# A change to a kernel

A Trainium2 kernel in Tile for eight cores. Each change is traced through the code before it is run; then its result is given, and at the end why.

## The inputs

From the reference program:

~~~python
kernel_name = 'mk_adj_preln_d2_adj_512_5e125e'
~~~

The reference program's inputs, by name, type and shape, before any split over the cores:

~~~text
x: bfloat16 [128, 128, 512]
adj: bfloat16 [128, 128, 128]
L0_gnn_W1: bfloat16 [1024, 512]
L0_gnn_b1: bfloat16 [1024]
L0_gnn_gamma: bfloat16 [1024]
L0_gnn_beta: bfloat16 [1024]
L0_gnn_W2: bfloat16 [512, 1024]
L0_gnn_b2: bfloat16 [512]
L1_gnn_W: bfloat16 [512, 1024]
~~~

## The kernel

This version passes the check below.

~~~python
from contextlib import ExitStack
import concourse.bass as bass
from concourse import mybir
from concourse.libnrt import get_dma_mask_from_physical, logical_to_physical_core_id
from concourse.masks import make_identity
BF = mybir.dt.bfloat16
F32 = mybir.dt.float32
ALU = mybir.AluOpType
ACTF = mybir.ActivationFunctionType
AX = mybir.AxisListType
ENG = mybir.EngineType
P = 128
NB = 16
NP = NB // 2
D = 512
DH = 1024
KD = D // P
KH = DH // P
NARMS = 256
ND = 12
def input_shard_spec():
    return {
        "x": (("core_a", "core_b", "hbm"), None, None),
        "adj": (("core_a", "core_b", "hbm"), None, None),
    }
def kernel(tc, ins, outs):
    with ExitStack() as es:
        _kernel(tc, ins, outs, es)
def _kernel(tc, ins, outs, es):
    nc = tc.nc
    x, adj = ins["x"], ins["adj"]
    W1, b1 = ins["L0_gnn_W1"], ins["L0_gnn_b1"]
    gamma, beta = ins["L0_gnn_gamma"], ins["L0_gnn_beta"]
    W2, b2, W = ins["L0_gnn_W2"], ins["L0_gnn_b2"], ins["L1_gnn_W"]
    out = outs[0]
    def pool(name, bufs, space=None):
        kw = {} if space is None else {"space": space}
        return es.enter_context(tc.tile_pool(name=name, bufs=bufs, **kw))
    PS = bass.MemoryType.PSUM
    const = pool("const", 1)
    landp = pool("land", 1)
    dramp = pool("landd", 1, bass.MemoryType.DRAM)
    sp_ = pool("setup", 1)
    gp = pool("gp", 2)
    bp = pool("bp", 3)
    sm = pool("small", 4)
    pab = pool("pab", 2, PS)
    pc = pool("pc", 1, PS)
    pst = pool("pst", 1, PS)
    pye = pool("pye", 2, PS)
    pd = pool("pd", 2, PS)
    land_s = landp.tile([P, NB - ND, 7, D], BF, name="land_s")
    land_d = dramp.tile([ND, 7, P, D], BF, name="land_d")
    bw2_d = dramp.tile([KD, P], F32, name="bw2_d")
    chunks = [(0, 2), (2, 2), (4, 4), (8, 8)]
    chunk_of = {b: ci for ci, (s, n) in enumerate(chunks) for b in range(s, s + n)}
    xs, adjs, wbs = [], [], []
    for ci, (s, n) in enumerate(chunks):
        xs.append(sp_.tile([P, n, D], BF, name=f"x{ci}"))
        adjs.append(sp_.tile([P, n, P], BF, name=f"adj{ci}"))
        wbs.append(sp_.tile([P, n, P], BF, name=f"wb{ci}"))
    def load_adj(ci, eng):
        s, n = chunks[ci]
        eng.dma_start(out=adjs[ci][:], in_=adj[s:s + n, :, :].rearrange("n c e -> c n e"))
    def load_wb(ci, eng):
        s, n = chunks[ci]
        eng.dma_start(out=wbs[ci][:], in_=adj[s:s + n, 0, :].partition_broadcast(P))
    def load_x(ci, eng):
        s, n = chunks[ci]
        eng.dma_start(out=xs[ci][:], in_=x[s:s + n, :, :].rearrange("n c d -> c n d"))
    w1t = const.tile([P, KD, DH], BF, name="w1t")
    w2t = const.tile([P, KH, D], BF, name="w2t")
    wt = const.tile([P, KH, D], BF, name="wt")
    vec = const.tile([24, P], BF, name="vec")
    b2b = const.tile([P, D], BF, name="b2b")
    load_adj(0, nc.sync)
    load_wb(0, nc.scalar)
    load_x(0, nc.sync)
    nc.sync.dma_start_transpose(out=w1t[:], in_=W1[:, :])
    nc.scalar.dma_start(out=vec[0:8, :], in_=b1[:].rearrange("(k p) -> k p", p=P))
    nc.scalar.dma_start(out=vec[8:16, :], in_=gamma[:].rearrange("(k p) -> k p", p=P))
    nc.scalar.dma_start(out=vec[16:24, :], in_=beta[:].rearrange("(k p) -> k p", p=P))
    load_adj(1, nc.sync)
    load_wb(1, nc.sync)
    load_x(1, nc.sync)
    nc.sync.dma_start_transpose(out=w2t[:], in_=W2[:, :])
    nc.sync.dma_start(out=b2b[:], in_=b2[:].partition_broadcast(P))
    ident = const.tile([P, P], BF, name="ident")
    make_identity(nc, ident[:])
    eps = const.tile([P, 1], F32, name="eps")
    nc.vector.memset(eps[:], 1e-5)
    ones = const.tile([P, P], BF, name="ones")
    nc.vector.memset(ones[:], 1.0)
    vcol = const.tile([P, 24], F32, name="vcol")
    gcol = const.tile([P, KH], F32, name="gcol")
    bcol = const.tile([P, KH], BF, name="bcol")
    gb = const.tile([P, KH, P], BF, name="gb")
    w2c = const.tile([P, KH, D], BF, name="w2c")
    wmean = const.tile([P, D], F32, name="wmean")
    bw2c = const.tile([P, KD], F32, name="bw2c")
    bw2 = const.tile([P, D], F32, name="bw2")
    def prep_vec():
        vps = pd.tile([P, 24], BF, tag="d", name="vps")
        nc.tensor.transpose(vps[:], vec[:], ident[0:24, 0:24])
        nc.vector.tensor_copy(vcol[:], vps[:])
        nc.vector.tensor_scalar(out=gcol[:], in0=vcol[:, 8:16], scalar1=1.0 / DH, scalar2=None, op0=ALU.mult)
        nc.vector.tensor_copy(bcol[:], vcol[:, 16:24])
        for k in range(KH):
            nc.gpsimd.tensor_scalar(out=gb[:, k, :], in0=ones[:], scalar1=gcol[:, k:k + 1], scalar2=None, op0=ALU.mult)
    def prep_w2():
        mps = pc.tile([P, D], F32, tag="c", name="mps")
        for k in range(KH):
            nc.tensor.matmul(mps[:], lhsT=gb[:, k, :], rhs=w2t[:, k, :], start=(k == 0), stop=(k == KH - 1))
        nc.scalar.copy(wmean[:], mps[:])
        bps = pst.tile([P, KD], F32, tag="s", name="bps")
        for o in range(KD):
            for k in range(KH):
                nc.tensor.matmul(bps[:, o:o + 1], lhsT=w2t[:, k, o * P:(o + 1) * P], rhs=bcol[:, k:k + 1],
                                 start=(k == 0), stop=(k == KH - 1))
        nc.scalar.copy(bw2c[:], bps[:])
        nc.scalar.dma_start(out=bw2_d[:, :].rearrange("o p -> p o"), in_=bw2c[:])
        nc.scalar.dma_start(out=bw2[:], in_=bw2_d[:, :].rearrange("o p -> (o p)").partition_broadcast(P))
        for k in range(KH):
            nc.vector.scalar_tensor_tensor(out=w2c[:, k, :], in0=w2t[:, k, :], scalar=vcol[:, 8 + k:9 + k], in1=wmean[:],
                                           op0=ALU.mult, op1=ALU.subtract)
    st = {}
    def setup(ci):
        s, n = chunks[ci]
        at, wb = adjs[ci], wbs[ci]
        fast = ci == 0
        e2 = nc.vector if ci < 2 else nc.gpsimd
        T = lambda nm, dt=BF: sp_.tile([P, n, P], dt, name=f"{nm}{ci}")
        H = T("H")
        nc.vector.tensor_scalar(out=H[:], in0=at[:], scalar1=0.0, scalar2=None, op0=ALU.not_equal)
        Hw = T("Hw")
        e2.tensor_tensor(out=Hw[:], in0=H[:], in1=wb[:], op=ALU.mult)
        dn = sp_.tile([P, 2 * n], F32, name=f"dn{ci}")
        nc.vector.tensor_reduce(out=dn[:, 0:n], in_=Hw[:], axis=AX.X, op=ALU.add)
        nc.vector.tensor_reduce(out=dn[:, n:], in_=at[:], axis=AX.X, op=ALU.add)
        dpos = sp_.tile([P, n], F32, name=f"dpos{ci}")
        nc.vector.tensor_scalar(out=dpos[:], in0=dn[:, 0:n], scalar1=0.0, scalar2=None, op0=ALU.is_gt)
        nc.vector.tensor_scalar(out=dn[:, 0:n], in0=dn[:, 0:n], scalar1=1e-30, scalar2=None, op0=ALU.max)
        nc.vector.tensor_scalar(out=dn[:, n:], in0=dn[:, n:], scalar1=1e-6, scalar2=None, op0=ALU.max)
        nc.vector.reciprocal(dn[:], dn[:])
        nc.vector.tensor_tensor(out=dn[:, 0:n], in0=dn[:, 0:n], in1=dpos[:], op=ALU.mult)
        HD, an = T("HD"), T("an")
        for b in range(n):
            e2.tensor_scalar(out=HD[:, b, :], in0=H[:, b, :], scalar1=dn[:, b:b + 1], scalar2=None, op0=ALU.mult)
        for b in range(n):
            e2.tensor_scalar(out=an[:, b, :], in0=at[:, b, :], scalar1=dn[:, n + b:n + b + 1], scalar2=None, op0=ALU.mult)
        HT, HDT = T("HT"), T("HDT")
        IA = sp_.tile([P, 2, n, P], BF, name=f"IA{ci}")
        for b in range(n):
            nc.gpsimd.tensor_copy(IA[:, 0, b, :], ident[:])
        if fast:
            hps = pd.tile([P, 3, n, P], BF, tag="d", name="hps")
            for b in range(n):
                nc.tensor.transpose(hps[:, 0, b, :], H[:, b, :], ident[:])
            for b in range(n):
                nc.tensor.transpose(hps[:, 1, b, :], HD[:, b, :], ident[:])
            for b in range(n):
                nc.tensor.transpose(hps[:, 2, b, :], an[:, b, :], ident[:])
            nc.scalar.copy(HT[:], hps[:, 0, :, :])
            nc.scalar.copy(IA[:, 1, :, :], hps[:, 2, :, :])
            hdt_src = lambda b: hps[:, 1, b, :]
        else:
            nc.sync.dma_start_transpose(out=HT[:], in_=H[:].rearrange("p n e -> p (n e)"))
            hd_t = T("hdt")
            nc.sync.dma_start_transpose(out=hd_t[:], in_=HD[:].rearrange("p n e -> p (n e)"))
            nc.sync.dma_start_transpose(out=IA[:, 1, :, :], in_=an[:].rearrange("p n e -> p (n e)"))
            hdt_src = lambda b: hd_t[:, b, :]
        be = sp_.tile([P, n], F32, name=f"be{ci}")
        nc.vector.tensor_reduce(out=be[:], in_=HT[:], axis=AX.X, op=ALU.add)
        bpos = sp_.tile([P, n], F32, name=f"bpos{ci}")
        nc.vector.tensor_scalar(out=bpos[:], in0=be[:], scalar1=0.0, scalar2=None, op0=ALU.is_gt)
        nc.vector.tensor_scalar(out=be[:], in0=be[:], scalar1=1.0, scalar2=None, op0=ALU.max)
        nc.vector.reciprocal(be[:], be[:])
        nc.vector.tensor_tensor(out=be[:], in0=be[:], in1=bpos[:], op=ALU.mult)
        for b in range(n):
            (nc.vector if fast else e2).tensor_scalar(out=HDT[:, b, :], in0=hdt_src(b), scalar1=be[:, b:b + 1], scalar2=None, op0=ALU.mult)
        st["c", ci] = (HT, HDT, IA)
    def ln_small(mv, n, tag):
        sd = sm.tile([P, n], F32, tag=f"sd{tag}", name="sd")
        nc.scalar.activation(sd[:], mv[:, :, 1], ACTF.Sqrt, bias=eps[:])
        rs = sm.tile([P, n], F32, tag=f"rs{tag}", name="rs")
        nc.vector.reciprocal(rs[:], sd[:])
        nm = sm.tile([P, n], F32, tag=f"nm{tag}", name="nm")
        nc.vector.scalar_tensor_tensor(out=nm[:], in0=mv[:, :, 0], scalar=-1.0, in1=rs[:], op0=ALU.mult, op1=ALU.mult)
        return rs, nm
    def ln1(p):
        ci = chunk_of[2 * p]
        o = 2 * p - chunks[ci][0]
        xt = xs[ci]
        mv = sm.tile([P, 2, 2], F32, tag="mv1", name="mv1")
        for b in range(2):
            bs = sm.tile([P, 6], F32, tag="bs1", name="bs1")
            nc.vector.bn_stats(out=bs[:], in_=xt[:, o + b, :])
            nc.vector.bn_aggr(out=mv[:, b, :], in_=bs[:])
        rs, nm = ln_small(mv, 2, "a")
        h = gp.tile([P, 2, D], BF, tag="h", name="h")
        for b in range(2):
            nc.scalar.activation(h[:, b, :], xt[:, o + b, :], ACTF.Relu, bias=nm[:, b:b + 1], scale=rs[:, b:b + 1])
        t = gp.tile([P, 2, D], BF, tag="t", name="t", bufs=3)
        for b in range(2):
            nc.gpsimd.tensor_tensor(out=t[:, b, :], in0=xt[:, o + b, :], in1=b2b[:], op=ALU.add)
            nc.gpsimd.tensor_tensor(out=t[:, b, :], in0=t[:, b, :], in1=h[:, b, :], op=ALU.add)
        st["h", p], st["t", p] = h, t
    def stage_a(p):
        ci = chunk_of[2 * p]
        o = 2 * p - chunks[ci][0]
        HT, HDT, _ = st["c", ci]
        h = st["h", p]
        aps = pab.tile([P, 2, P], F32, tag="ab", name="aps")
        for b in range(2):
            nc.tensor.matmul(aps[:, b, :], lhsT=HT[:, o + b, :], rhs=HDT[:, o + b, :], start=True, stop=True)
        AT = gp.tile([P, 2, P], BF, tag="AT", name="AT", bufs=3)
        nc.scalar.copy(AT[:], aps[:])
        st["AT", p] = AT
        aht = gp.tile([P, KD, 2 * P], BF, tag="aht", name="aht")
        for k2 in range(KD // 2):
            ps = pab.tile([P, 2, 2, P], F32, tag="ab", name="psa")
            for kk in range(2):
                k = 2 * k2 + kk
                for b in range(2):
                    nc.tensor.matmul(ps[:, kk, b, :], lhsT=h[:, b, k * P:(k + 1) * P], rhs=AT[:, b, :], start=True, stop=True)
            (nc.scalar.copy if k2 else nc.vector.tensor_copy)(aht[:, 2 * k2:2 * k2 + 2, :], ps[:].rearrange("p k b c -> p k (b c)"))
        st["aht", p] = aht
    def stage_b(p, half):
        aht = st["aht", p]
        if half == 0:
            st["r", p] = gp.tile([P, 2, KH, 2 * P], BF, tag="r", name="r")
        r = st["r", p]
        for m2 in range(half * KH // 4, (half + 1) * KH // 4):
            ps = pab.tile([P, 2, 2 * P], F32, tag="ab", name="psb")
            for mm in range(2):
                m = 2 * m2 + mm
                for k in range(KD):
                    nc.tensor.matmul(ps[:, mm, :], lhsT=w1t[:, k, m * P:(m + 1) * P], rhs=aht[:, k, :], start=(k == 0), stop=(k == KD - 1))
            for mm in range(2):
                m = 2 * m2 + mm
                nc.scalar.activation(r[:, 0, m, :], ps[:, mm, :], ACTF.Relu, bias=vcol[:, m:m + 1])
        if half == 1:
            nc.vector.tensor_tensor(out=r[:, 1, :, :], in0=r[:, 0, :, :], in1=r[:, 0, :, :], op=ALU.mult)
            t4 = gp.tile([P, 2, 4, 2 * P], BF, tag="t4", name="t4", bufs=1)
            nc.vector.tensor_tensor(out=t4[:], in0=r[:, :, 0:4, :], in1=r[:, :, 4:8, :], op=ALU.add)
            t2 = gp.tile([P, 2, 2, 2 * P], BF, tag="t2", name="t2", bufs=1)
            nc.vector.tensor_tensor(out=t2[:], in0=t4[:, :, 0:2, :], in1=t4[:, :, 2:4, :], op=ALU.add)
            t1 = gp.tile([P, 2, 2 * P], BF, tag="t1", name="t1")
            nc.vector.tensor_tensor(out=t1[:], in0=t2[:, :, 0, :], in1=t2[:, :, 1, :], op=ALU.add)
            st["t1", p] = t1
    def stats(p):
        t1 = st["t1", p]
        sps = pst.tile([P, 2, 2], F32, tag="s", name="sps")
        for j in range(2):
            for b in range(2):
                nc.tensor.matmul(sps[:, j, b:b + 1], lhsT=t1[:, j, b * P:(b + 1) * P], rhs=ones[:, 0:1], start=True, stop=True)
        m = sm.tile([P, 2, 2], F32, tag="m", name="m")
        nc.vector.tensor_scalar(out=m[:], in0=sps[:], scalar1=1.0 / DH, scalar2=None, op0=ALU.mult)
        v = sm.tile([P, 2], F32, tag="v", name="v")
        nc.vector.tensor_tensor(out=v[:], in0=m[:, 0, :], in1=m[:, 0, :], op=ALU.mult)
        nc.vector.tensor_tensor(out=v[:], in0=m[:, 1, :], in1=v[:], op=ALU.subtract)
        nc.vector.tensor_scalar(out=v[:], in0=v[:], scalar1=0.0, scalar2=None, op0=ALU.max)
        sd = sm.tile([P, 2], F32, tag="sdc", name="sdc")
        nc.scalar.activation(sd[:], v[:], ACTF.Sqrt, bias=eps[:])
        rs = sm.tile([P, 2], F32, tag="rsc", name="rsc")
        nc.vector.reciprocal(rs[:], sd[:])
        st["rs", p] = rs
    def stage_c(i):
        p, b = divmod(i, 2)
        r = st["r", p]
        cps = pc.tile([P, D], F32, tag="c", name="cps")
        for k in range(KH):
            nc.tensor.matmul(cps[:], lhsT=r[:, 0, k, b * P:(b + 1) * P], rhs=w2c[:, k, :], start=(k == 0), stop=(k == KH - 1))
        if b == 0:
            stats(p)
        rs = st["rs", p]
        xw = bp.tile([P, D], BF, tag="xw", name="xw")
        nc.vector.scalar_tensor_tensor(out=xw[:], in0=cps[:], scalar=rs[:, b:b + 1], in1=bw2[:], op0=ALU.mult, op1=ALU.add)
        st["xw", i] = xw
    def stage_y(i):
        p, b = divmod(i, 2)
        AT, t, xw = st["AT", p], st["t", p], st["xw", i]
        yps = pye.tile([P, D], F32, tag="ye", name="yps")
        nc.tensor.matmul(yps[:], lhsT=AT[:, b, :], rhs=xw[:], start=True, stop=True)
        x1 = bp.tile([P, D], F32, tag="x1", name="x1")
        nc.vector.tensor_tensor(out=x1[:], in0=yps[:], in1=t[:, b, :], op=ALU.add)
        bs = sm.tile([P, 6], F32, tag="bs2", name="bs2")
        nc.vector.bn_stats(out=bs[:], in_=x1[:])
        mv = sm.tile([P, 1, 2], F32, tag="mv2", name="mv2")
        nc.vector.bn_aggr(out=mv[:, 0, :], in_=bs[:])
        rs, nm = ln_small(mv, 1, "b")
        h2 = bp.tile([P, D], BF, tag="h2", name="h2")
        nc.scalar.activation(h2[:], x1[:], ACTF.Relu, bias=nm[:], scale=rs[:])
        st["x1", i], st["h2", i] = x1, h2
    def stage_d(i):
        ci = chunk_of[i]
        o = i - chunks[ci][0]
        IA = st["c", ci][2]
        h2 = st["h2", i]
        cat = bp.tile([P, KD, 2, P], BF, tag="cat", name="cat")
        for k2 in range(KD // 2):
            dps = pd.tile([P, 2, 2, P], F32, tag="d", name="dps")
            for kk in range(2):
                k = 2 * k2 + kk
                nc.tensor.matmul(dps[:, kk, :, :], lhsT=h2[:, k * P:(k + 1) * P], rhs=IA[:, :, o, :], start=True, stop=True)
            nc.scalar.copy(cat[:, 2 * k2:2 * k2 + 2, :, :], dps[:])
        st["cat", i] = cat
    def stage_e(i, cc):
        cat, x1 = st["cat", i], st["x1", i]
        ops = pye.tile([P, D], F32, tag="ye", name="ops")
        j = 0
        for k in range(KD):
            for half in range(2):
                nc.tensor.matmul(ops[:], lhsT=cat[:, k, half, :], rhs=wt[:, half * KD + k, :], start=(j == 0), stop=(j == KH - 1))
                j += 1
        ob = bp.tile([P, D], BF, tag="ob", name="ob")
        nc.vector.scalar_tensor_tensor(out=ob[:], in0=ops[:], scalar=0.0, in1=x1[:], op0=ALU.max, op1=ALU.add)
        send(i, ob, cc)
    out_r = out[:, :, :].rearrange("(r n) c d -> n r c d", r=8)
    def send(n, ob, cc):
        for arm in tc.SwitchCoreId([ENG.Pool, ENG.SP], n=NARMS):
            lg = arm.logical
            rank = lg % 8
            phys = lambda r: logical_to_physical_core_id(lg - rank + r, arm.node_id_4, trn_type="TRN2")
            root = phys(0)
            if rank == 0:
                if n == 0:
                    cc.wait_entry_barrier(synchronizes=[])
                total = sum(bin(get_dma_mask_from_physical(phys(r), root)).count("1") for r in range(1, 8))
                nc.sync.dma_start(out=out[n, :, :], in_=ob[:])
                if n < ND:
                    src, dst = land_d[n, :, :, :], out_r[n, 1:8, :, :]
                else:
                    src, dst = land_s[:, n - ND, :, :], out_r[n, 1:8, :, :].rearrange("r c d -> c r d")
                cc.wait_inc(cc.sems[n], total, acquire=[src])
                nc.sync.dma_start(out=dst, in_=src)
            else:
                dst = land_d[n, rank - 1, :, :] if n < ND else land_s[:, n - ND, rank - 1, :]
                cc.remote_dma(dst, ob[:], remote_sem=cc.sems[n], pid=root % 8, routing_id=arm.pa.rid,
                              dma_engine_mask=get_dma_mask_from_physical(phys(rank), root))
    with tc.manual_schedule(engines={ENG.PE}):
        setup(0)
        ln1(0)
        prep_vec()
        stage_a(0)
        stage_b(0, 0)
        stage_b(0, 1)
        setup(1)
        ln1(1)
        prep_w2()
        load_adj(2, nc.sync)
        load_wb(2, nc.sync)
        load_adj(3, nc.sync)
        load_wb(3, nc.sync)
        load_x(2, nc.sync)
        nc.sync.dma_start_transpose(out=wt[:], in_=W[:, :])
        load_x(3, nc.sync)
        setup(2)
        setup(3)
        cc = None
        for i in range(NB + 1):
            p, b = divmod(i, 2)
            more = p + 1 < NP
            if i < NB:
                if b == 0 and more:
                    stage_a(p + 1)
                stage_c(i)
            if i >= 1:
                stage_d(i - 1)
            if i < NB:
                if more:
                    stage_b(p + 1, b)
                stage_y(i)
                if b == 0 and p + 2 < NP:
                    ln1(p + 2)
            if i >= 1:
                if cc is None:
                    cc = es.enter_context(tc.collective(replica_groups=[list(range(8))], shared_outs=[land_d[:], land_s[:]], sems=NB))
                stage_e(i - 1, cc)
~~~

## The check

Each version is built for the chip and then run in the instruction-level simulator with its race detector on. The run must end, and the outputs must be finite and agree with the reference within bounds. A version can fail by a data race, a semaphore race, a deadlock, NaN or inf, wrong values, a read of memory that it has not written, or a refusal by the build. The simulator fills memory that was never written with NaN and refuses most reads of bytes that still belong to an earlier tile. Tile gives a tile its slot at its first write; tiles of one tag take their slots in the order in which the code first writes them, while other ready work may be reordered; a deadlock over slots is found when the kernel is built.

## Change 1, to the kernel above

~~~diff
--- before.py
+++ after.py
@@ -17,7 +17,7 @@
 KD = D // P
 KH = DH // P
 NARMS = 256
-ND = 12
+ND = 13
 def input_shard_spec():
     return {
         "x": (("core_a", "core_b", "hbm"), None, None),
@@ -41,8 +41,8 @@
     landp = pool("land", 1)
     dramp = pool("landd", 1, bass.MemoryType.DRAM)
     sp_ = pool("setup", 1)
-    gp = pool("gp", 2)
-    bp = pool("bp", 3)
+    gp = pool("gp", 3)
+    bp = pool("bp", 4)
     sm = pool("small", 4)
     pab = pool("pab", 2, PS)
     pc = pool("pc", 1, PS)
@@ -74,17 +74,16 @@
     vec = const.tile([24, P], BF, name="vec")
     b2b = const.tile([P, D], BF, name="b2b")
     load_adj(0, nc.sync)
-    load_wb(0, nc.scalar)
-    load_x(0, nc.sync)
+    load_x(0, nc.scalar)
+    load_wb(0, nc.sync)
     nc.sync.dma_start_transpose(out=w1t[:], in_=W1[:, :])
-    nc.scalar.dma_start(out=vec[0:8, :], in_=b1[:].rearrange("(k p) -> k p", p=P))
     nc.scalar.dma_start(out=vec[8:16, :], in_=gamma[:].rearrange("(k p) -> k p", p=P))
-    nc.scalar.dma_start(out=vec[16:24, :], in_=beta[:].rearrange("(k p) -> k p", p=P))
+    nc.gpsimd.dma_start(out=vec[0:8, :], in_=b1[:].rearrange("(k p) -> k p", p=P))
+    nc.gpsimd.dma_start(out=vec[16:24, :], in_=beta[:].rearrange("(k p) -> k p", p=P))
     load_adj(1, nc.sync)
     load_wb(1, nc.sync)
     load_x(1, nc.sync)
     nc.sync.dma_start_transpose(out=w2t[:], in_=W2[:, :])
-    nc.sync.dma_start(out=b2b[:], in_=b2[:].partition_broadcast(P))
     ident = const.tile([P, P], BF, name="ident")
     make_identity(nc, ident[:])
     eps = const.tile([P, 1], F32, name="eps")
@@ -92,7 +91,7 @@
     ones = const.tile([P, P], BF, name="ones")
     nc.vector.memset(ones[:], 1.0)
     vcol = const.tile([P, 24], F32, name="vcol")
-    gcol = const.tile([P, KH], F32, name="gcol")
+    gcol = const.tile([P, KH], BF, name="gcol")
     bcol = const.tile([P, KH], BF, name="bcol")
     gb = const.tile([P, KH, P], BF, name="gb")
     w2c = const.tile([P, KH, D], BF, name="w2c")
@@ -105,8 +104,7 @@
         nc.vector.tensor_copy(vcol[:], vps[:])
         nc.vector.tensor_scalar(out=gcol[:], in0=vcol[:, 8:16], scalar1=1.0 / DH, scalar2=None, op0=ALU.mult)
         nc.vector.tensor_copy(bcol[:], vcol[:, 16:24])
-        for k in range(KH):
-            nc.gpsimd.tensor_scalar(out=gb[:, k, :], in0=ones[:], scalar1=gcol[:, k:k + 1], scalar2=None, op0=ALU.mult)
+        nc.vector.tensor_copy(gb[:], gcol[:].unsqueeze(2).to_broadcast([P, KH, P]))
     def prep_w2():
         mps = pc.tile([P, D], F32, tag="c", name="mps")
         for k in range(KH):
@@ -121,6 +119,11 @@
         nc.scalar.dma_start(out=bw2_d[:, :].rearrange("o p -> p o"), in_=bw2c[:])
         nc.scalar.dma_start(out=bw2[:], in_=bw2_d[:, :].rearrange("o p -> (o p)").partition_broadcast(P))
         for k in range(KH):
+            if k > 4:
+                w2g = gp.tile([P, D], BF, tag="w2g", name="w2g", bufs=2)
+                nc.scalar.activation(w2g[:], w2t[:, k, :], ACTF.Copy, scale=vcol[:, 8 + k:9 + k])
+                nc.gpsimd.tensor_tensor(out=w2c[:, k, :], in0=w2g[:], in1=wmean[:], op=ALU.subtract)
+                continue
             nc.vector.scalar_tensor_tensor(out=w2c[:, k, :], in0=w2t[:, k, :], scalar=vcol[:, 8 + k:9 + k], in1=wmean[:],
                                            op0=ALU.mult, op1=ALU.subtract)
     st = {}
@@ -128,11 +131,11 @@
         s, n = chunks[ci]
         at, wb = adjs[ci], wbs[ci]
         fast = ci == 0
-        e2 = nc.vector if ci < 2 else nc.gpsimd
+        e2 = nc.gpsimd if ci == 3 else nc.vector
         T = lambda nm, dt=BF: sp_.tile([P, n, P], dt, name=f"{nm}{ci}")
         H = T("H")
         nc.vector.tensor_scalar(out=H[:], in0=at[:], scalar1=0.0, scalar2=None, op0=ALU.not_equal)
-        Hw = T("Hw")
+        Hw = HD = wb
         e2.tensor_tensor(out=Hw[:], in0=H[:], in1=wb[:], op=ALU.mult)
         dn = sp_.tile([P, 2 * n], F32, name=f"dn{ci}")
         nc.vector.tensor_reduce(out=dn[:, 0:n], in_=Hw[:], axis=AX.X, op=ALU.add)
@@ -143,17 +146,22 @@
         nc.vector.tensor_scalar(out=dn[:, n:], in0=dn[:, n:], scalar1=1e-6, scalar2=None, op0=ALU.max)
         nc.vector.reciprocal(dn[:], dn[:])
         nc.vector.tensor_tensor(out=dn[:, 0:n], in0=dn[:, 0:n], in1=dpos[:], op=ALU.mult)
-        HD, an = T("HD"), T("an")
+        an = at
         for b in range(n):
             e2.tensor_scalar(out=HD[:, b, :], in0=H[:, b, :], scalar1=dn[:, b:b + 1], scalar2=None, op0=ALU.mult)
         for b in range(n):
-            e2.tensor_scalar(out=an[:, b, :], in0=at[:, b, :], scalar1=dn[:, n + b:n + b + 1], scalar2=None, op0=ALU.mult)
+            if ci < 2:
+                nc.scalar.activation(an[:, b, :], at[:, b, :], ACTF.Copy, scale=dn[:, n + b:n + b + 1])
+            else:
+                nc.gpsimd.tensor_scalar(out=an[:, b, :], in0=at[:, b, :], scalar1=dn[:, n + b:n + b + 1], scalar2=None, op0=ALU.mult)
         HT, HDT = T("HT"), T("HDT")
         IA = sp_.tile([P, 2, n, P], BF, name=f"IA{ci}")
-        for b in range(n):
-            nc.gpsimd.tensor_copy(IA[:, 0, b, :], ident[:])
+        be = sp_.tile([P, n], F32, name=f"be{ci}")
         if fast:
             hps = pd.tile([P, 3, n, P], BF, tag="d", name="hps")
+            beps = pst.tile([P, n], F32, tag="s", name="beps")
+            for b in range(n):
+                nc.tensor.matmul(beps[:, b:b + 1], lhsT=H[:, b, :], rhs=ones[:, 0:1], start=True, stop=True)
             for b in range(n):
                 nc.tensor.transpose(hps[:, 0, b, :], H[:, b, :], ident[:])
             for b in range(n):
@@ -165,12 +173,14 @@
             hdt_src = lambda b: hps[:, 1, b, :]
         else:
             nc.sync.dma_start_transpose(out=HT[:], in_=H[:].rearrange("p n e -> p (n e)"))
-            hd_t = T("hdt")
+            hd_t = HDT
             nc.sync.dma_start_transpose(out=hd_t[:], in_=HD[:].rearrange("p n e -> p (n e)"))
             nc.sync.dma_start_transpose(out=IA[:, 1, :, :], in_=an[:].rearrange("p n e -> p (n e)"))
             hdt_src = lambda b: hd_t[:, b, :]
-        be = sp_.tile([P, n], F32, name=f"be{ci}")
-        nc.vector.tensor_reduce(out=be[:], in_=HT[:], axis=AX.X, op=ALU.add)
+        if fast:
+            nc.vector.tensor_copy(be[:], beps[:])
+        else:
+            nc.vector.tensor_reduce(out=be[:], in_=HT[:], axis=AX.X, op=ALU.add)
         bpos = sp_.tile([P, n], F32, name=f"bpos{ci}")
         nc.vector.tensor_scalar(out=bpos[:], in0=be[:], scalar1=0.0, scalar2=None, op0=ALU.is_gt)
         nc.vector.tensor_scalar(out=be[:], in0=be[:], scalar1=1.0, scalar2=None, op0=ALU.max)
@@ -178,6 +188,8 @@
         nc.vector.tensor_tensor(out=be[:], in0=be[:], in1=bpos[:], op=ALU.mult)
         for b in range(n):
             (nc.vector if fast else e2).tensor_scalar(out=HDT[:, b, :], in0=hdt_src(b), scalar1=be[:, b:b + 1], scalar2=None, op0=ALU.mult)
+        for b in range(n):
+            nc.gpsimd.tensor_copy(IA[:, 0, b, :], ident[:])
         st["c", ci] = (HT, HDT, IA)
     def ln_small(mv, n, tag):
         sd = sm.tile([P, n], F32, tag=f"sd{tag}", name="sd")
@@ -200,22 +212,23 @@
         h = gp.tile([P, 2, D], BF, tag="h", name="h")
         for b in range(2):
             nc.scalar.activation(h[:, b, :], xt[:, o + b, :], ACTF.Relu, bias=nm[:, b:b + 1], scale=rs[:, b:b + 1])
-        t = gp.tile([P, 2, D], BF, tag="t", name="t", bufs=3)
+        t = gp.tile([P, 2, D], BF, tag="t", name="t", bufs=5)
         for b in range(2):
             nc.gpsimd.tensor_tensor(out=t[:, b, :], in0=xt[:, o + b, :], in1=b2b[:], op=ALU.add)
             nc.gpsimd.tensor_tensor(out=t[:, b, :], in0=t[:, b, :], in1=h[:, b, :], op=ALU.add)
         st["h", p], st["t", p] = h, t
-    def stage_a(p):
+    def stage_g(p):
         ci = chunk_of[2 * p]
         o = 2 * p - chunks[ci][0]
         HT, HDT, _ = st["c", ci]
-        h = st["h", p]
-        aps = pab.tile([P, 2, P], F32, tag="ab", name="aps")
+        aps = pst.tile([P, 2, P], F32, tag="s", name="aps")
         for b in range(2):
             nc.tensor.matmul(aps[:, b, :], lhsT=HT[:, o + b, :], rhs=HDT[:, o + b, :], start=True, stop=True)
-        AT = gp.tile([P, 2, P], BF, tag="AT", name="AT", bufs=3)
+        AT = gp.tile([P, 2, P], BF, tag="AT", name="AT", bufs=5)
         nc.scalar.copy(AT[:], aps[:])
         st["AT", p] = AT
+    def stage_a(p):
+        h, AT = st["h", p], st["AT", p]
         aht = gp.tile([P, KD, 2 * P], BF, tag="aht", name="aht")
         for k2 in range(KD // 2):
             ps = pab.tile([P, 2, 2, P], F32, tag="ab", name="psa")
@@ -239,14 +252,18 @@
             for mm in range(2):
                 m = 2 * m2 + mm
                 nc.scalar.activation(r[:, 0, m, :], ps[:, mm, :], ACTF.Relu, bias=vcol[:, m:m + 1])
+    def tree(p, half):
+        r = st["r", p]
+        s0, s1, s2 = half * 4, half * 4 + 2, half * 4 + 4
+        nc.vector.tensor_tensor(out=r[:, 1, s0:s2, :], in0=r[:, 0, s0:s2, :], in1=r[:, 0, s0:s2, :], op=ALU.mult)
+        t2 = gp.tile([P, 2, 2, 2 * P], BF, tag="t2", name="t2", bufs=2)
+        nc.vector.tensor_tensor(out=t2[:], in0=r[:, :, s0:s1, :], in1=r[:, :, s1:s2, :], op=ALU.add)
+        th = gp.tile([P, 2, 2 * P], BF, tag=f"th{half}", name="th", bufs=2)
+        nc.vector.tensor_tensor(out=th[:], in0=t2[:, :, 0, :], in1=t2[:, :, 1, :], op=ALU.add)
+        st["th", p, half] = th
         if half == 1:
-            nc.vector.tensor_tensor(out=r[:, 1, :, :], in0=r[:, 0, :, :], in1=r[:, 0, :, :], op=ALU.mult)
-            t4 = gp.tile([P, 2, 4, 2 * P], BF, tag="t4", name="t4", bufs=1)
-            nc.vector.tensor_tensor(out=t4[:], in0=r[:, :, 0:4, :], in1=r[:, :, 4:8, :], op=ALU.add)
-            t2 = gp.tile([P, 2, 2, 2 * P], BF, tag="t2", name="t2", bufs=1)
-            nc.vector.tensor_tensor(out=t2[:], in0=t4[:, :, 0:2, :], in1=t4[:, :, 2:4, :], op=ALU.add)
-            t1 = gp.tile([P, 2, 2 * P], BF, tag="t1", name="t1")
-            nc.vector.tensor_tensor(out=t1[:], in0=t2[:, :, 0, :], in1=t2[:, :, 1, :], op=ALU.add)
+            t1 = gp.tile([P, 2, 2 * P], BF, tag="t1", name="t1", bufs=2)
+            (nc.gpsimd if p else nc.vector).tensor_tensor(out=t1[:], in0=st["th", p, 0][:], in1=th[:], op=ALU.add)
             st["t1", p] = t1
     def stats(p):
         t1 = st["t1", p]
@@ -271,8 +288,6 @@
         cps = pc.tile([P, D], F32, tag="c", name="cps")
         for k in range(KH):
             nc.tensor.matmul(cps[:], lhsT=r[:, 0, k, b * P:(b + 1) * P], rhs=w2c[:, k, :], start=(k == 0), stop=(k == KH - 1))
-        if b == 0:
-            stats(p)
         rs = st["rs", p]
         xw = bp.tile([P, D], BF, tag="xw", name="xw")
         nc.vector.scalar_tensor_tensor(out=xw[:], in0=cps[:], scalar=rs[:, b:b + 1], in1=bw2[:], op0=ALU.mult, op1=ALU.add)
@@ -305,7 +320,7 @@
                 nc.tensor.matmul(dps[:, kk, :, :], lhsT=h2[:, k * P:(k + 1) * P], rhs=IA[:, :, o, :], start=True, stop=True)
             nc.scalar.copy(cat[:, 2 * k2:2 * k2 + 2, :, :], dps[:])
         st["cat", i] = cat
-    def stage_e(i, cc):
+    def stage_e(i):
         cat, x1 = st["cat", i], st["x1", i]
         ops = pye.tile([P, D], F32, tag="ye", name="ops")
         j = 0
@@ -313,9 +328,9 @@
             for half in range(2):
                 nc.tensor.matmul(ops[:], lhsT=cat[:, k, half, :], rhs=wt[:, half * KD + k, :], start=(j == 0), stop=(j == KH - 1))
                 j += 1
-        ob = bp.tile([P, D], BF, tag="ob", name="ob")
+        ob = bp.tile([P, D], BF, tag="ob", name="ob", bufs=10)
         nc.vector.scalar_tensor_tensor(out=ob[:], in0=ops[:], scalar=0.0, in1=x1[:], op0=ALU.max, op1=ALU.add)
-        send(i, ob, cc)
+        send(i, ob, coll["cc"])
     out_r = out[:, :, :].rearrange("(r n) c d -> n r c d", r=8)
     def send(n, ob, cc):
         for arm in tc.SwitchCoreId([ENG.Pool, ENG.SP], n=NARMS):
@@ -338,42 +353,77 @@
                 dst = land_d[n, rank - 1, :, :] if n < ND else land_s[:, n - ND, rank - 1, :]
                 cc.remote_dma(dst, ob[:], remote_sem=cc.sems[n], pid=root % 8, routing_id=arm.pa.rid,
                               dma_engine_mask=get_dma_mask_from_physical(phys(rank), root))
+    coll = {}
+    def open_cc():
+        coll["cc"] = es.enter_context(tc.collective(replica_groups=[list(range(8))], shared_outs=[land_d[:], land_s[:]], sems=NB))
     with tc.manual_schedule(engines={ENG.PE}):
         setup(0)
         ln1(0)
         prep_vec()
+        stage_g(0)
         stage_a(0)
+        setup(1)
+        ln1(1)
+        nc.sync.dma_start(out=b2b[:], in_=b2[:].partition_broadcast(P))
+        load_adj(2, nc.sync)
+        load_wb(2, nc.sync)
+        load_x(2, nc.sync)
         stage_b(0, 0)
         stage_b(0, 1)
-        setup(1)
-        ln1(1)
+        tree(0, 0)
         prep_w2()
-        load_adj(2, nc.sync)
-        load_wb(2, nc.sync)
+        stage_g(1)
+        stage_a(1)
+        tree(0, 1)
+        stage_b(1, 0)
+        stats(0)
+        stage_b(1, 1)
+        setup(2)
+        ln1(2)
+        nc.sync.dma_start_transpose(out=wt[:], in_=W[:, :])
         load_adj(3, nc.sync)
         load_wb(3, nc.sync)
-        load_x(2, nc.sync)
-        nc.sync.dma_start_transpose(out=wt[:], in_=W[:, :])
         load_x(3, nc.sync)
-        setup(2)
-        setup(3)
-        cc = None
-        for i in range(NB + 1):
+        for i in range(NB):
             p, b = divmod(i, 2)
-            more = p + 1 < NP
-            if i < NB:
-                if b == 0 and more:
-                    stage_a(p + 1)
+            q = p + 2
+            if i == 0:
+                stage_g(2)
+                stage_c(0)
+                stage_a(2)
+            else:
+                if b == 0 and q < NP:
+                    stage_a(q)
                 stage_c(i)
+            if b == 1:
+                if q + 1 < NP:
+                    stage_g(q + 1)
+                if p + 1 < NP:
+                    stats(p + 1)
+            if i >= 2:
+                stage_e(i - 2)
+            elif q < NP:
+                stage_b(q, b)
+            stage_y(i)
+            if i == 0:
+                tree(1, 0)
+                tree(1, 1)
+            elif i == 1:
+                tree(2, 0)
+                tree(2, 1)
+            elif b == 1 and q < NP:
+                tree(q, 0)
+            elif b == 0 and p > 1 and q - 1 < NP:
+                tree(q - 1, 1)
             if i >= 1:
                 stage_d(i - 1)
-            if i < NB:
-                if more:
-                    stage_b(p + 1, b)
-                stage_y(i)
-                if b == 0 and p + 2 < NP:
-                    ln1(p + 2)
-            if i >= 1:
-                if cc is None:
-                    cc = es.enter_context(tc.collective(replica_groups=[list(range(8))], shared_outs=[land_d[:], land_s[:]], sems=NB))
-                stage_e(i - 1, cc)
+            if i >= 2 and q < NP:
+                stage_b(q, b)
+            if b == 0 and q + 1 < NP:
+                ln1(q + 1)
+            if i == 0:
+                setup(3)
+                open_cc()
+        stage_e(NB - 2)
+        stage_d(NB - 1)
+        stage_e(NB - 1)
~~~

### Trace

1. The hunks, in the diff's order.
- `ND = 13`: `land_d` becomes [13, 7, P, D], `land_s` [P, 3, 7, D].
- `gp` 3 and `bp` 4 buffers.
- Queues of the first loads change; the `vec` rows move between queues; the DMA that fills `b2b` leaves the preamble.
- `gcol` is BF16; `gb` is one broadcast copy on Vector.
- `prep_w2`: k = 5, 6, 7 go through `w2g`, Scalar and GpSimd.
- `setup`: `Hw = HD = wb`, `an = at`, `hd_t = HDT`; `beps` in tag "s"; the `ident` copies move later.
- `ln1`: `t` has 5 buffers. `stage_g` is split from `stage_a`; `aps` moves to `pst`, tag "s".
- `tree` replaces the sums in `stage_b`; `stats` leaves `stage_c`; `ob` has 10 buffers; `cc` is opened by `open_cc`.
- The main sequence is rewritten, with the `b2b` DMA after `ln1(1)`.

2. `ND`. For n = 12, `land_d[12, ...]` is its last row. For n = 13, 14, 15, `land_s` indices are 0, 1, 2 of 3. The root reads the same halves, with `cc.sems[n]` and n up to 15 under `sems=NB`. Indices agree on both sides.

3. Space, per partition. Const: four 8192-byte weights, `b2b` 1024, `gb`, `wmean` and `bw2` 2048 each, small tiles about 992, together 40928. Landing: 3*7*512*2 = 21504. Setup: x 16384, adj and wb 8192, H, HT and HDT 12288, IA 8192, small about 600, together 45656. `gp`: h 6144, t 10240, AT 2560, aht 6144, r 3*8192 = 24576, t2 4096, th0 and th1 4096, t1 2048, w2g 2048, together 61952. `bp`: xw 4096, x1 8192, h2 4096, cat 8192, ob 10240, together 34816. `small`: 14 tags at 128, so 1792. The sum is 206648. The Trainium skill's SBUF page leaves about 208 KiB, 212992 bytes, so it fits by about 6 KiB. PSUM is 2+1+1+2+2 = 8 banks, unchanged.

4. Preamble. Does every `vec` row have a writer before the transpose in `prep_vec`? Rows 0:8 and 16:24 come from `nc.gpsimd.dma_start`, rows 8:16 from `nc.scalar.dma_start`, all before `prep_vec`. Yes.

5. `b2b`. The old line `nc.sync.dma_start(out=b2b[:], in_=b2[:].partition_broadcast(P))` stood before all calls. It is now gone from there. Who writes `b2b` before its first read? The readers are in `ln1`: `nc.gpsimd.tensor_tensor(out=t[:, b, :], in0=xt[:, o + b, :], in1=b2b[:], op=ALU.add)`. The call order is `setup(0)`, `ln1(0)`, `prep_vec()`, `stage_g(0)`, `stage_a(0)`, `setup(1)`, `ln1(1)`, and only then the `b2b` DMA. So `ln1(0)` traces two reads, b = 0 and 1, and `ln1(1)` two more, ahead of any write. No memset or other tile covers `b2b`, which is a const tile with its own slot and `name="b2b"`. The `t` instructions are not postponed: `ln1` emits them directly. Dependencies are recorded in traced order, so a later write to `b2b` cannot become a producer of these reads; at most the DMA must wait for the readers. Hence the four additions for pairs 0 and 1 take bytes that were never written, and the tile does not even have a slot at that point. This is certain on every schedule.

6. `gb`: `gcol[:].unsqueeze(2).to_broadcast([P, KH, P])` gives [P, 8, 128], the shape of `gb`; BF16 on both sides, Vector, SBUF. The rounding equals that of the former BF16 output. For k = 5..7, Scalar writes `w2g`, GpSimd reads `w2g` and `wmean`, both in SBUF. Two slots serve three tiles, each freed by its GpSimd read. The product rounded to BF16 costs a little precision only.

7. `setup` aliases. `Hw` written into `wb` from `wb` is exact in-place; the reduction reads it before `HD` overwrites it, a tracked write-after-read. `an = at`: the row-sum of `at` is taken and inverted before the scaling, and `H` has been made. `hd_t = HDT`: the scaling per b is in place. `beps` sums `H` over its partitions by matmul, equal to the free-axis sum of `HT`. The two columns in one bank are each `start=True, stop=True`, so clearing bits loses nothing.

8. PSUM tag "s", one slot, PE order manual: `beps`, `aps`(0), `bps`, `aps`(1), `sps`(0), `aps`(2), then at i = 1 `aps`(3), `sps`(1). Each is evacuated by Vector or Scalar from inputs already issued. For `sps`(0), `t1` comes from `tree(0, 1)`, after `stage_b(0, 1)`. No cycle appears.

9. Loop. i = 0: `stage_c(0)` has `rs` 0; `stage_a(2)` has `h` 2 and `AT` 2; `stage_b(2, 0)` makes `r` 2 in the third slot; `tree(1, *)` follows `stage_b(1, *)`; `ln1(3)` finds chunk 2; `setup(3)` and `open_cc()` run. i = 1: `stage_g(3)`, `stats(1)`, `stage_b(2, 1)`, `tree(2, *)`, `stage_d(0)`. i = 2: `stage_a(3)`, `stage_c(2)` with `rs` 1, `stage_e(0)` with `cat` 0 and `coll["cc"]`. i = 7: q = 5, `stage_g(6)`, `stats(4)` after `tree(4, 1)` of i = 6, `stage_e(5)`. i = 12: `tree(7, 1)`; i = 13: `stats(7)`. i = 15 leaves `stage_e(14)`, `stage_d(15)`, `stage_e(15)`. Every `st` key is set first. `r` q reuses the slot of q-3, whose last reader is an earlier `stage_c`. `x1` and `cat` with 4 buffers cover a lag of 2.

10. Weighing. The rewrite of the sequence, aliases and banks holds up in these steps. One fault remains and it is met early: in `ln1(0)`, `b2b` is read before its only DMA is issued. NaN in outputs would be its consequence if the read were let through; the unwritten read itself comes first. The forecast is a failure by a read of memory never written.

Verdict before the run: it reads memory that it has not written, or goes out of bounds (chance of passing: 3 in 100).

### Result

The version read memory that it had not written, or went out of bounds.

~~~text
concourse.bass_interp.WorkerFailure: Worker process crashed during simulation: 1 (exit code 1), 2 (exit code 1), 3 (exit code 1), 4 (exit code 1), 5 (exit code 1), 6 (exit code 1), 7 (exit code 1), 8 (exit code 1)
Worker 1 raised RuntimeError: Attempt to read data for sbuf tensor b2b_148 (id: 23) accessed memory that's uninitialized
(The other workers' errors are in this exception's `raised`, and on stderr.)
~~~

## Trying a fix

Step 5 of the trace found this fault. The message's `b2b_148` is the const tile `b2b`, read by GpSimd in `ln1(0)` and `ln1(1)` ahead of its only DMA. The repair must trace that DMA before `ln1(0)`; all eight workers share this code.

~~~diff
--- before.py
+++ after.py
@@ -359,4 +359,5 @@
     with tc.manual_schedule(engines={ENG.PE}):
         setup(0)
+        nc.sync.dma_start(out=b2b[:], in_=b2[:].partition_broadcast(P))
         ln1(0)
         prep_vec()
@@ -365,5 +366,4 @@
         setup(1)
         ln1(1)
-        nc.sync.dma_start(out=b2b[:], in_=b2[:].partition_broadcast(P))
         load_adj(2, nc.sync)
         load_wb(2, nc.sync)
~~~

With the DMA traced before `ln1(0)`, all additions that read `b2b` depend on it, for every pair. The tile, its size and the count of DMAs stay the same, so the SBUF sum of 206648 bytes per partition holds. The other late loads, `wt` and chunks 2 and 3, are traced before their readers. What remains is a fault behind the first one, in the new PE order or the eight-core sends, where the recount finds no cycle. Chance of passing: 87 in 100.

The patched version passed the check.

The run confirms that the forecast held: the unwritten read is gone and no second fault shows in the simulator; the patched version was not run on a chip. The patch cures the fault. It gives up the later place of the `b2b` load, behind `ln1(1)`, and nothing else of the change. The former place in the preamble would serve as well. The other hunks passed together; none was proven alone.

## Why change 1 failed

The deciding rule comes from the code's order and from the way Tile records dependencies in that order: a later write never becomes the producer of an earlier read, and can only be ordered behind it. Before the change, the preamble's DMA stood ahead of every call of `ln1`, so each addition waited for it.

A chip would be harmed too. The four additions would take whatever bytes SBUF held. `t` is added into `x1` in `stage_y`, and `x1` into `ob`, so batches 0 to 3 of each core would be wrong. The failing version was not run on a chip.

The trace in hindsight. The forecast was right, and step 5 decided it. Recounted: the space sum of about 206648 bytes (the small setup tiles come to 544, which the trace rounds to about 600), the eight PSUM banks, the 14 tags of `small`, and the loop trips for i = 0, 1, 2, 7, 12, 13 and 15 agree with the code.

The failing run by itself does not test the aliases. The patched version keeps those lines and passes, which supports steps 6 to 9 as far as the simulator checks. The trace named no second fault, and none appeared.

To carry over. When a change moves the load that fills a tile later in a Tile kernel, list every traced read of that tile, including reads inside helper functions called in between, and check that the load still comes before the first one.
